# A change to a kernel

A Trainium2 kernel in raw Bass. Each change is traced through the code before it is run; then its result is given, and at the end why.

## The inputs

From the reference program:

~~~python
kernel_name = 'mk_macaron_d1_jaxref_r8_f149ac'
_drawn_inputs = setup_inputs
def setup_inputs(seed: int=0):
    np.random.seed(seed)
    _w = jnp.asarray
    def _L0_attn_setup():
        import jax, jax.numpy as jnp
        import numpy as np
        H = 512
        D = H // 4
        key = jax.random.key(seed)
        k1, k2, k3, k4, k5 = jax.random.split(key, 5)
        x = jax.random.normal(k1, (4, 512, H), dtype=jnp.float32)
        s_in = 1.0 / np.sqrt(H)
        Wqkv = jax.random.normal(k2, (H, 3 * D), dtype=jnp.float32) * s_in
        bqkv = jax.random.normal(k3, (3 * D,), dtype=jnp.float32) * 0.01
        Wo = jax.random.normal(k4, (D, H), dtype=jnp.float32) * (1.0 / np.sqrt(D))
        bo = jax.random.normal(k5, (H,), dtype=jnp.float32) * 0.01
        return {'x': x, 'Wqkv': Wqkv, 'bqkv': bqkv, 'Wo': Wo, 'bo': bo}
    _L0_attn_in = _L0_attn_setup()
    def _L0_ffn_setup():
        import jax, jax.numpy as jnp
        import numpy as np
        TOP_K = 2
        key = jax.random.key(seed)
        k0, k1, k2 = jax.random.split(key, 3)
        B, S, D, H, E = (4, 256, 512, 512, 8)
        sc = 1.0 / np.sqrt(D).astype(np.float32)
        x = jax.random.normal(k0, (B, S, D), dtype=jnp.float32)
        W_gate = jax.random.normal(k1, (D, E), dtype=jnp.float32) * sc
        b_gate = jnp.zeros((E,), dtype=jnp.float32)
        W_e = jax.random.normal(k2, (E, D, H), dtype=jnp.float32) * sc
        b_e = jnp.zeros((E, H), dtype=jnp.float32)
        return {'x': x, 'W_gate': W_gate, 'b_gate': b_gate, 'W_e': W_e, 'b_e': b_e}
    _L0_ffn_in = _L0_ffn_setup()
    _d = {'L0_attn_x': _L0_attn_in['x'], 'L0_attn_Wqkv': _L0_attn_in['Wqkv'], 'L0_attn_bqkv': _L0_attn_in['bqkv'], 'L0_attn_Wo': _L0_attn_in['Wo'], 'L0_attn_bo': _L0_attn_in['bo'], 'L0_ffn_W_gate': _L0_ffn_in['W_gate'], 'L0_ffn_b_gate': _L0_ffn_in['b_gate'], 'L0_ffn_W_e': _L0_ffn_in['W_e'], 'L0_ffn_b_e': _L0_ffn_in['b_e']}
    _x0 = _d['L0_attn_x']
    _d['L0_attn_x'] = jax.random.normal(jax.random.fold_in(jax.random.key(seed), 1), (4, 256, 512), dtype=_x0.dtype)
    del _x0
    return _d
def setup_inputs(seed=0):
    import zlib
    import numpy as np
    out = dict(_drawn_inputs(seed))
    spreads = {'L0_ffn_b_gate': (0.0, 0.1), 'L0_ffn_b_e': (0.0, 0.1)}
    factors = {'L0_attn_bqkv': 2.964, 'L0_attn_bo': 4.171}
    for name, (base, spread) in spreads.items():
        noise = np.random.default_rng([zlib.crc32(name.encode()), seed]).standard_normal(out[name].shape)
        drawn = base * np.exp(spread * noise) if base else spread * noise
        out[name] = jnp.asarray(drawn.astype(out[name].dtype))
    for name, factor in factors.items():
        out[name] = (out[name] * factor).astype(out[name].dtype)
    return out
~~~

## The kernel

This version passes the check below. Parts that the changes do not touch are left out, as marked.

~~~python
from contextlib import ExitStack
import concourse.bass as bass
from concourse import mybir
P = 128
ALU = mybir.AluOpType
ACT = mybir.ActivationFunctionType
F32 = mybir.dt.float32
F32R = mybir.dt.float32r
BF16 = mybir.dt.bfloat16
I32 = mybir.dt.int32
U32 = mybir.dt.uint32
AX_X = mybir.AxisListType.X
EPS = 1e-5
TOP_K = 2
def macaron_kernel(nc, x_in, w_qkv, b_qkv, w_o, b_o, w_gate, b_gate, w_e, b_e, out):
    B, S, H = x_in.shape
    E, _, HO = w_e.shape
    D = w_o.shape[0]
    T = B * S
    NT = T // P
    NC = H // P
    TB = S // P
    J = NT * TOP_K
    NS = T * TOP_K // P + E - 1
    WE = NC * H
    SCALE = float(D) ** -0.5
    HALF_MEAN = 0.5 / TOP_K
    NO_PAIR = 2 * TOP_K * T
# ... lines 29 to 32 left out
    with ExitStack() as ctx:
        def sb(name, shape, dt=F32, at=ctx):
            return at.enter_context(nc.sbuf_tensor(name, shape, dt))
        def psum(name, shape):
            return ctx.enter_context(nc.psum_tensor(name, shape, F32))
        def sem(name):
            return ctx.enter_context(nc.semaphore(name))
        xn_dram = [nc.dram_tensor(f"xn_dram{f}", [T, H], F32, kind="Internal") for f in range(2)]
        z_dram = [nc.dram_tensor(f"z_dram{f}", [TOP_K * T, H], F32, kind="Internal") for f in range(2)]
        XN = 4
        XG = 4
        YB = 4
        ZB = 2
        ZT = 6
        RAW = 3
        x = sb("x", [P, NT, H])
        whi = sb("whi", [P, E * WE], F32R)
        wlo = sb("wlo", [P, E * WE], F32R)
        be_bc = sb("be_bc", [P, E * H])
        wqkv = sb("wqkv", [P, NC, 3 * D])
        wo = sb("wo", [P, H])
        wg = sb("wg", [P, NC, E])
        bg_bc = sb("bg_bc", [P, E])
        bo_bc = sb("bo_bc", [P, H])
        bv_bc = sb("bv_bc", [P, D])
        bqk = sb("bqk", [P, 2])
        stats = sb("stats", [P, XN, 6])
        mv = sb("mv", [P, XN, 2])
        var_eps = sb("var_eps", [P, XN])
        rstd = sb("rstd", [P, XN])
        neg_half = sb("neg_half", [P, TB])
        logit = sb("logit", [P, TB, E])
        top = sb("top", [P, TB, 8])
        topi = sb("topi", [P, TB, 8], U32)
        topf = sb("topf", [P, TB, TOP_K])
        onehot = sb("onehot", [P, NT, TOP_K, E], BF16)
        ident = sb("ident", [P, P])
        before = sb("before", [P, P], BF16)
# ... lines 71 to 76 left out
        part_id = sb("part_id", [P, 1])
        place_id = sb("place_id", [P, J])
        zeros_e = sb("zeros_e", [P, E])
        above = sb("above", [P, E, NT])
        ntile = sb("ntile", [P, E])
        incl = sb("incl", [P, E])
        excl = sb("excl", [P, E])
        slot_e = sb("slot_e", [P, NT, E])
        picked = sb("picked", [P, NT, TOP_K, E])
        slot = sb("slot", [P, J])
        slot_u = sb("slot_u", [P, J], U32)
        slot_bits = sb("slot_bits", [P, J], U32)
# ... lines 89 to 97 left out
        pinv = sb("pinv", [P, TB])
        with ExitStack() as shared:
            xn = sb("xn", [P, XN, H], at=shared)
            xt_gate = sb("xt_gate", [P, 2, H], at=shared)
            with ExitStack() as part:
                mark = sb("mark", [P, 2, J, NS], BF16, at=part)
                in_tile = sb("in_tile", [P, J, NS], at=part)
                passed = sb("passed", [1, NS, E], at=part)
                row_hot = sb("row_hot", [P, J, P], BF16, at=part)
                raw = sb("raw", [P, RAW, WE // 2], at=part)
            with ExitStack() as part:
                z_att = sb("z_att", [P, ZB, TOP_K, H], at=part)
                xt_att = sb("xt_att", [P, NC, S], at=part)
# ... lines 111 to 123 left out
        ZR = [z_att, z_end]
        tp_ps = [psum(f"tp_ps{i}", [P, 512]) for i in range(2)]
# ... lines 126 to 129 left out
        g_ps = psum("g_ps", [P, 512])
        rk_ps = psum("rk_ps", [P, 512])
        y_ps = [y0_ps, qk_ps]
        gate_ps = g_ps[:, 0:TB * E].rearrange("p (t e) -> p t e", e=E)
        rank = rk_ps[:, 0:(NT + 1) * E].rearrange("p (t e) -> p t e", e=E)
        list_ps = g_ps[:, 0:NS]
        CONSTS = 11
        ATT_LOADS = 5
        x_in_sem = [sem(f"x_loaded{b}") for b in range(B)]
        gate_in = sem("gate_weights_loaded")
        be_in = sem("be_loaded")
        raw_in = [sem(f"raw_loaded{s}") for s in range(RAW)]
        att_in = sem("attention_weights_loaded")
        const_made = sem("const_made")
        const_step = sem("const_step")
        be_done = sem("be_done")
        be_copied = sem("be_copied")
        hi_made = sem("hi_made")
        lo_made_dve = sem("lo_made_dve")
        lo_made_pool = sem("lo_made_pool")
        dve_step = sem("dve_step")
        var_made = sem("var_made")
        rstd_made = sem("rstd_made")
        xn_made = sem("xn_made")
        xn_stored = [sem(f"xn_stored{s}") for s in range(XN)]
        tp_full = sem("tp_full")
        tp_copied = sem("tp_copied")
        gate_done = sem("gate_done")
        logit_read = sem("logit_read")
        onehot_made = sem("onehot_made")
        rank_done = sem("rank_done")
        slots_made = sem("slots_made")
# ... lines 162 to 190 left out
        def of(kind, b):
            return [(kind, i) for i in range(TB * b, TB * (b + 1))]
        uses = [u for b in range(B) for u in of("g0", b)] + [("exp0", t) for t in range(NS)]
        uses += of("att", 0)
        norms = [u for b in range(B) for u in of("g0", b)] + of("att", 0) + of("att", 1)
# ... lines 196 to 198 left out
        uses += of("g1", B - 1) + [("exp1", t) for t in range(NS)]
        use_no = {u: n for n, u in enumerate(uses)}
        norm_no = {u: n for n, u in enumerate(norms)}
        def stores_from(s, upto):
            return sum(1 for n in range(upto) if n % XN == s and norms[n][0] != "att")
        DVE_HALVES = [3, 6, 9, 12, 15]
        POOL_HALVES = [n for n in range(2 * E) if n not in DVE_HALVES]
        def lo_made(n):
            if n in DVE_HALVES:
                return lo_made_dve, DVE_HALVES.index(n) + 1
            return lo_made_pool, POOL_HALVES.index(n) + 1
        def half(w, n):
            return w[:, n * (WE // 2):(n + 1) * (WE // 2)]
        def split_lo(eng, n, done):
            eng.wait_ge(hi_made, n + 1)
            eng.tensor_tensor(half(wlo, n), raw[:, n % RAW, :], half(whi, n).bitcast(F32),
                              ALU.subtract).then_inc(done, 1)
        HEAD, STEP = 2, 4
        LOOPS = (NS - 1 - HEAD) // STEP
        REST = HEAD + LOOPS * STEP
# ... lines 219 to 222 left out
        def _(sp):
            for b in range(B):
                sp.dma_start(x[:, TB * b:TB * (b + 1), :],
                             x_rows[b * S:(b + 1) * S, :].rearrange("(t p) h -> p t h", p=P)
                             ).then_inc(x_in_sem[b], 16)
            for n in range(2 * E):
                if n >= RAW:
                    sp.wait_ge(*lo_made(n - RAW))
                rows = w_e[n // 2].rearrange("(c p) h -> p c h", p=P)
                sp.dma_start(raw[:, n % RAW, :].rearrange("p (c h) -> p c h", h=H),
                             rows[:, NC // 2 * (n % 2):NC // 2 * (n % 2 + 1), :]
                             ).then_inc(raw_in[n % RAW], 16)
            sp.dma_start(wqkv[:], w_qkv.rearrange("(c p) n -> p c n", p=P)).then_inc(att_in, 16)
            sp.dma_start(wo[:], w_o).then_inc(att_in, 16)
            def load_z(f, i):
                ring = (ZB, ZT)[f]
                if i == 0:
                    for s in range(YB):
                        sp.wait_ge(scattered[s], 16 * (f + 1) * slot_uses(YB, s))
                if i >= ring:
                    sp.wait_ge(x_ffn, f * NT + i - ring + 1)
                sp.dma_start(ZR[f][:, i % ring, :, :],
                             z_dram[f].rearrange("(k t p) h -> t p k h", k=TOP_K, p=P)[i]
                             ).then_inc(z_in[f][i % ring], 16)
            for i in range(NT):
                load_z(0, i)
            for i in range(min(ZT, NT)):
                load_z(1, i)
            for i in range(NT):
                sp.wait_ge(x_ffn, NT + i + 1)
                sp.dma_start(out_rows[i * P:(i + 1) * P, :], x[:, i, :]).then_inc(out_stored, 16)
                if i + ZT < NT:
                    load_z(1, i + ZT)
            sp.wait_ge(out_stored, 16 * NT)
        @block.gpsimd
        def _(pool):
            steps = [0]
            def link(ins):
                steps[0] += 1
                ins.then_inc(const_step, 1)
                pool.wait_ge(const_step, steps[0])
# ... lines 264 to 271 left out
            pool.affine_select(out=before[:], in_=ones[:], compare_op=ALU.is_gt, fill=0.0, base=0,
                               pattern=[[1, P]], channel_multiplier=-1).then_inc(const_made, 1)
            pool.iota(iota_r[:], pattern=[[1, P]], base=0, channel_multiplier=0,
                      allow_small_or_imprecise_dtypes=True).then_inc(const_made, 1)
            pool.iota(iota_t[:], pattern=[[1, NS]], base=0, channel_multiplier=0,
                      allow_small_or_imprecise_dtypes=True).then_inc(const_made, 1)
            pool.iota(thresh[:], pattern=[[0, E], [P, NT]], base=0, channel_multiplier=0,
                      allow_small_or_imprecise_dtypes=True).then_inc(const_made, 1)
            pool.iota(part_id[:], pattern=[[0, 1]], base=0, channel_multiplier=1,
                      allow_small_or_imprecise_dtypes=True).then_inc(const_made, 1)
            pool.iota(place_id[:].rearrange("p (t k) -> p t k", k=TOP_K), pattern=[[P, NT], [T, TOP_K]],
                      base=-NO_PAIR, channel_multiplier=0,
                      allow_small_or_imprecise_dtypes=True).then_inc(const_made, 1)
            pool.memset(zeros_e[:], 0.0).then_inc(const_made, 1)
            pool.wait_ge(const_made, CONSTS)
            def deviations(kind, b):
                n = norm_no[(kind, TB * b)]
                s = n % XN
                pool.wait_ge(var_made, n // TB + 1)
                if n >= XN:
                    pool.wait_ge(xn_made, n - XN + TB)
                pool.tensor_tensor(rstd[:, s:s + TB], var_eps[:, s:s + TB], neg_half[:], ALU.pow
                                   ).then_inc(rstd_made, 1)
            def gather(f, t):
                if t >= XG:
                    pool.wait_ge(tp_full, use_no[(f"exp{f}", t - XG)] + 1)
                pool.indirect_dma_start(
                    out=xg[:, t % XG, :], out_offset=None, in_=xn_dram[f][:, :],
                    in_offset=bass.IndirectOffsetOnAxis(ap=tok[:, t:t + 1], axis=0)
                ).then_inc(gathered[t % XG], 16)
# ... lines 302 to 306 left out
                ).then_inc(scattered[t % YB], 16)
            def experts(f):
                pool.wait_ge(tok_made, f + 1)
                for s in range(XN):
                    pool.wait_ge(xn_stored[s], 16 * stores_from(s, len(norms) if f else NT))
                for t in range(XG):
                    gather(f, t)
                for t in range(NS):
                    if t + XG < NS:
                        gather(f, t + XG)
                    scatter(f, t)
            def sum_z(i):
                pool.wait_ge(z_in[0][i % ZB], 16 * (i // ZB + 1))
                z = ZR[0][:, i % ZB, :, :]
                pool.tensor_tensor(z[:, 0, :], z[:, 0, :], z[:, 1, :], ALU.add).then_inc(z_summed, 1)
            def add_bo(b):
                for i in range(TB * b, TB * (b + 1)):
                    pool.wait_ge(xn_made, norm_no[("att", i)] + 1)
                    pool.tensor_tensor(x[:, i, :], x[:, i, :], bo_bc[:], ALU.add).then_inc(bo_added, 1)
            def attention_input(b):
                for i in range(TB * b, TB * (b + 1)):
                    sum_z(i)
                deviations("att", b)
            todo = list(POOL_HALVES)
            for b in range(B):
                deviations("g0", b)
                for n in todo[:2]:
                    split_lo(pool, n, lo_made_pool)
                todo = todo[2:]
            for n in todo:
                split_lo(pool, n, lo_made_pool)
            experts(0)
            pool.wait_ge(att_in, 16 * ATT_LOADS)
# ... lines 340 to 350 left out
        def _(act):
            act.dma_start(be_bc[0:1, :], b_e.rearrange("(a e) h -> a (e h)", a=1)).then_inc(be_in, 16)
            act.dma_start(wg[:], w_gate.rearrange("(c p) e -> p c e", p=P)).then_inc(gate_in, 16)
            act.dma_start(bg_bc[:], b_gate.partition_broadcast(P)).then_inc(gate_in, 16)
            def copy_be(e):
                act.wait_ge(be_done, e + 1)
                act.activation(be_bc[:, e * H:(e + 1) * H], y_ps[e % 2][:], ACT.Copy).then_inc(be_copied, 1)
            def split_hi(n):
                act.wait_ge(raw_in[n % RAW], 16 * (n // RAW + 1))
                act.activation(half(whi, n), raw[:, n % RAW, :], ACT.Copy).then_inc(hi_made, 1)
            def store_xn(f, i):
                m = norm_no[(f"g{f}", i)]
                act.wait_ge(xn_made, m + 1)
                act.dma_start(xn_dram[f][i * P:(i + 1) * P, :], xn[:, m % XN, :]
                              ).then_inc(xn_stored[m % XN], 16)
            def copy_gate(f, b):
                for i in range(TB * b, TB * (b + 1)):
                    n = use_no[(f"g{f}", i)]
                    store_xn(f, i)
                    if f * B + b:
                        act.wait_ge(gate_done, f * B + b)
                    act.wait_ge(tp_full, n + 1)
                    act.activation(xt_gate[:, i % 2, :], tp_ps[n % 2][:], ACT.Copy).then_inc(tp_copied, 1)
            def copy_att(b):
                for i in range(TB * b, TB * (b + 1)):
                    n = use_no[("att", i)]
                    if b:
                        act.wait_ge(v_done, b)
                    act.wait_ge(tp_full, n + 1)
                    act.activation(xt_att[:, :, (i % TB) * P:(i % TB + 1) * P],
                                   tp_ps[n % 2][:].rearrange("p (c t) -> p c t", c=NC),
                                   ACT.Copy).then_inc(tp_copied, 1)
            def experts(f):
                n0 = use_no[(f"exp{f}", 0)]
                def hi_rows(t, full, done):
                    act.wait_ge(tp_full, full)
                    if done is not None:
                        act.wait_ge(exp_done, done)
                    act.activation(xt_hi[:, t % 2, :], tp_ps[(n0 + t) % 2][:], ACT.Copy
                                   ).then_inc(tp_copied, 1)
                def relu(t, made, sent):
                    act.wait_ge(ypre_made, made)
                    if sent is not None:
                        act.wait_ge(scattered[t % YB], sent)
                    act.activation(yrow[:, t % YB, :], ypre[:, t % 2, :], ACT.Relu,
                                   scale=HALF_MEAN).then_inc(yrow_made, 1)
                def sent(t):
                    return 16 * (f * slot_uses(YB, t % YB) + t // YB)
                def tile(t):
                    if t + 1 < NS:
                        hi_rows(t + 1, n0 + t + 2, f * NS + t or None)
                    relu(t, f * NS + t + 1, sent(t) or None)
                hi_rows(0, n0 + 1, None)
                for t in range(HEAD + STEP):
                    tile(t)
                with act.Fori(1, LOOPS) as r:
                    for j in range(STEP):
                        t = HEAD + j
                        hi_rows(t + 1, r * STEP + (n0 + t + 2), r * STEP + (f * NS + t))
                        relu(t, r * STEP + (f * NS + t + 1), r * (16 * STEP // YB) + sent(t))
                for t in range(REST, NS):
                    tile(t)
            def copy_qk(b):
                act.wait_ge(qk_done, b + 1)
                if b:
                    act.wait_ge(score_done, b)
                for j in range(2):
                    act.activation(qk[:, j, :], qk_ps[:, j * S:(j + 1) * S], ACT.Identity,
                                   bias=bqk[:, j:j + 1]).then_inc(qk_copied, 1)
            def softmax(b):
                act.wait_ge(nmax_made, b + 1)
# ... lines 422 to 426 left out
                                   bias=nmax[:, q:q + 1], scale=SCALE,
                                   accum_out=psumrow[:, q:q + 1]).then_inc(prob_made, 1)
            halves = list(range(2 * E))
            for e in range(4):
                copy_be(e)
            for b in range(B):
                copy_gate(0, b)
                for n in halves[:(2, 3, 3, 8)[b]]:
                    split_hi(n)
                halves = halves[(2, 3, 3, 8)[b]:]
                if b == 1:
                    for e in range(4, E):
                        copy_be(e)
            act.dma_start(bqk[:], b_qkv[0:2 * D].rearrange("(j d) -> d j", j=2),
                          allow_slow_non_contiguous=True).then_inc(att_in, 16)
            act.dma_start(bv_bc[:], b_qkv[2 * D:3 * D].partition_broadcast(P)).then_inc(att_in, 16)
            act.dma_start(bo_bc[:], b_o.partition_broadcast(P)).then_inc(att_in, 16)
            experts(0)
            act.wait_ge(att_in, 16 * ATT_LOADS)
            copy_att(0)
            copy_qk(0)
            for b in range(B):
                softmax(b)
                if b + 1 < B:
                    copy_att(b + 1)
                if b >= 1:
                    copy_gate(1, b - 1)
                if b + 1 < B:
                    copy_qk(b + 1)
                act.wait_ge(pt_done, b + 1)
                if b:
# ... lines 458 to 460 left out
                act.wait_ge(ot_done, b + 1)
                act.activation(ot, vo_ps[:, 0:S], ACT.Copy).then_inc(ot_copied, 1)
            copy_gate(1, B - 1)
            experts(1)
        @block.tensor
        def _(pe):
            def broadcast_be(e):
                if e >= 2:
                    pe.wait_ge(be_copied, e - 1)
                pe.matmul(y_ps[e % 2][:], ones_row[:], be_bc[0:1, e * H:(e + 1) * H],
                          start=True, stop=True).then_inc(be_done, 1)
            def transpose_xn(kind, b):
                for i in range(TB * b, TB * (b + 1)):
                    n, m = use_no[(kind, i)], norm_no[(kind, i)]
                    pe.wait_ge(xn_made, m + 1)
                    if n >= 2:
                        if n - 2 in exp_uses:
                            pe.wait_ge(xt_made, exp_uses[n - 2] + 1)
                        else:
                            pe.wait_ge(tp_copied, n - 1)
                    for c in range(NC):
                        last = pe.transpose(tp_ps[n % 2][:, c * P:(c + 1) * P],
                                            xn[:, m % XN, c * P:(c + 1) * P], ident[:])
                    last.then_inc(tp_full, 1)
            exp_uses = {n: int(kind[-1]) * NS + t for n, (kind, t) in enumerate(uses) if kind[:3] == "exp"}
            def gate(f, b):
                pe.wait_ge(tp_copied, use_no[(f"g{f}", TB * (b + 1) - 1)] + 1)
                if f * B + b:
                    pe.wait_ge(logit_read, f * B + b)
                for i in range(TB):
                    for c in range(NC):
                        last = pe.matmul(gate_ps[:, i, :], xt_gate[:, i, c * P:(c + 1) * P], wg[:, c, :],
                                         start=(c == 0), stop=(c == NC - 1))
                last.then_inc(gate_done, 1)
            def count(f, b):
                pe.wait_ge(onehot_made, f * B + b + 1)
                if f and b == 0:
                    pe.wait_ge(slots_made, 1)
                for i in range(TB * b, TB * (b + 1)):
                    for k in range(TOP_K):
                        pe.matmul(rank[:, i, :], before[:], onehot[:, i, k, :],
                                  start=(i == 0 and k == 0), stop=False, skip_group_check=True)
                        rest = onehot[:, i, k, :].unsqueeze(1).broadcast_to([P, NT - i, E])
                        last = pe.matmul(rank[:, i + 1:NT + 1, :], ones[:], rest,
                                         start=False, stop=(i == NT - 1 and k == TOP_K - 1),
                                         skip_group_check=True)
                if b == B - 1:
                    last.then_inc(rank_done, 1)
            def token_list(f):
                pe.wait_ge(mark_made, f + 1)
                for j in range(J):
                    pe.wait_ge(row_hot_made, f * J + j + 1)
                    for a in range(2):
                        last = pe.matmul(list_ps, row_hot[:, j, :], mark[:, a, j, :],
                                         start=(j == 0 and a == 0), stop=(j == J - 1 and a == 1))
                last.then_inc(list_done, 1)
# ... lines 517 to 590 left out
            def transpose_prob(b):
                pe.wait_ge(prob_made, TB * (b + 1))
                for k in range(TB):
                    for q in range(TB):
                        last = pe.transpose(sp_ps[:, k * S + q * P:k * S + (q + 1) * P],
                                            prob[:, q, k * P:(k + 1) * P], ident[:])
                last.then_inc(pt_done, 1)
            def mix_v(b):
                pe.wait_ge(pt_copied, b + 1)
                pe.wait_ge(v_made, min(b + 2, B))
                for k in range(TB):
                    last = pe.matmul(vo_ps[:, 0:S], v_ring[b % 2][:, k, :], pt[:, k, :],
                                     start=(k == 0), stop=(k == TB - 1))
                last.then_inc(ot_done, 1)
            def project_out(b):
                pe.wait_ge(ot_copied, b + 1)
                for q in range(TB):
# ... lines 608 to 610 left out
                    pe.matmul(y0_ps[:], ot[:, q * P:(q + 1) * P], wo[:], start=True, stop=True
                              ).then_inc(wo_done, 1)
            pe.wait_ge(const_made, CONSTS)
            pe.wait_ge(be_in, 16)
            for e in range(4):
                broadcast_be(e)
            pe.wait_ge(gate_in, 32)
            transpose_xn("g0", 0)
            for b in range(B):
                if b + 1 < B:
                    transpose_xn("g0", b + 1)
                gate(0, b)
                if b:
                    count(0, b - 1)
                if b == 1:
                    for e in range(4, E):
                        broadcast_be(e)
            count(0, B - 1)
            token_list(0)
            experts(0)
            pe.wait_ge(att_in, 16 * ATT_LOADS)
# ... lines 632 to 634 left out
            for b in range(B):
# ... lines 636 to 641 left out
                    project_qk(b + 1)
                if b >= 1:
                    gate(1, b - 1)
                transpose_prob(b)
                if b + 1 < B:
                    project_v(b + 1)
                mix_v(b)
                if b >= 1:
                    count(1, b - 1)
                project_out(b)
            transpose_xn("g1", B - 1)
            gate(1, B - 1)
            count(1, B - 1)
            token_list(1)
            experts(1)
        @block.vector
        def _(dve):
            steps = [0]
            def step(ins):
                steps[0] += 1
                ins.then_inc(dve_step, 1)
                return steps[0]
            def link(ins):
                dve.wait_ge(dve_step, step(ins))
            def moments(kind, b):
                n = norm_no[(kind, TB * b)]
                s = n % XN
                read = [step(dve.bn_stats(stats[:, s + i, :], x[:, TB * b + i, :])) for i in range(TB)]
                for i in range(TB):
                    dve.wait_ge(dve_step, read[i])
                    last = step(dve.bn_aggr(mv[:, s + i, :], stats[:, s + i, :]))
                dve.wait_ge(dve_step, last)
                if n >= XN:
                    dve.wait_ge(rstd_made, (n - XN) // TB + 1)
                dve.tensor_scalar(var_eps[:, s:s + TB], mv[:, s:s + TB, 1], EPS, None,
                                  ALU.add).then_inc(var_made, 1)
            def normalise(kind, b):
                for i in range(TB * b, TB * (b + 1)):
                    n = norm_no[(kind, i)]
                    s = n % XN
                    if n >= XN:
                        dve.wait_ge(tp_full, use_no[norms[n - XN]] + 1)
                        if stores_from(s, n):
                            dve.wait_ge(xn_stored[s], 16 * stores_from(s, n))
                    dve.wait_ge(rstd_made, n // TB + 1)
                    dve.tensor_scalar(xn[:, s, :], x[:, i, :], mv[:, s, 0:1], rstd[:, s:s + 1],
                                      ALU.subtract, ALU.mult).then_inc(xn_made, 1)
            def choose(f, b):
                m = f * B + b
                dve.wait_ge(gate_done, m + 1)
                dve.tensor_tensor(logit[:], gate_ps, bg_bc[:].unsqueeze(1).broadcast_to([P, TB, E]),
                                  ALU.add).then_inc(logit_read, 1)
                dve.wait_ge(logit_read, m + 1)
                tops = [step(dve.max(top[:, i, :], logit[:, i, :])) for i in range(TB)]
                for i in range(TB):
                    dve.wait_ge(dve_step, tops[i])
                    last = step(dve.max_index(topi[:, i, :], top[:, i, :], logit[:, i, :]))
                dve.wait_ge(dve_step, last)
                link(dve.tensor_copy(topf[:], topi[:, :, 0:TOP_K]))
                dve.tensor_tensor(onehot[:, TB * b:TB * (b + 1), :, :],
                                  iota_e[:].unsqueeze(1).unsqueeze(1).broadcast_to([P, TB, TOP_K, E]),
                                  topf[:].unsqueeze(3).broadcast_to([P, TB, TOP_K, E]),
                                  ALU.is_equal).then_inc(onehot_made, 1)
# ... lines 705 to 739 left out
            def experts(f):
                n0 = use_no[(f"exp{f}", 0)]
                def lo_rows(t, copied):
                    dve.wait_ge(tp_copied, copied)
                    dve.tensor_tensor(xt_lo[:, t % 2, :], tp_ps[(n0 + t) % 2][:],
                                      xt_hi[:, t % 2, :].bitcast(F32), ALU.subtract).then_inc(xt_made, 1)
                def bias(t, tile_no, done, used):
                    e = dve.value_load(eid[0:1, bass.ds(tile_no, 1)], min_val=0, max_val=E - 1)
                    dve.wait_ge(exp_done, done)
                    if used is not None:
                        dve.wait_ge(yrow_made, used)
                    dve.tensor_tensor(ypre[:, t % 2, :], y_ps[t % 2][:],
                                      be_bc[:, bass.ds(e * H, H)], ALU.add).then_inc(ypre_made, 1)
                def tile(t):
                    if t + 1 < NS:
                        lo_rows(t + 1, n0 + t + 2)
                    bias(t, t, f * NS + t + 1, f * NS + t - 1 if f or t >= 2 else None)
                dve.wait_ge(eid_made, f + 1)
                lo_rows(0, n0 + 1)
                for t in range(HEAD):
                    tile(t)
                with dve.Fori(0, LOOPS) as r:
                    for j in range(STEP):
                        t = HEAD + j
                        lo_rows(t + 1, r * STEP + (n0 + t + 2))
                        bias(t, r * STEP + t, r * STEP + (f * NS + t + 1), r * STEP + (f * NS + t - 1))
                for t in range(REST, NS):
                    tile(t)
# ... lines 768 to 787 left out
                dve.tensor_tensor(v_ring[b % 2][:], vo_ps[:, 0:TB * D].rearrange("p (t d) -> p t d", t=TB),
                                  bv_bc[:].unsqueeze(1).broadcast_to([P, TB, D]), ALU.add
                                  ).then_inc(v_made, 1)
            dve.wait_ge(const_made, CONSTS)
            dve.wait_ge(x_in_sem[0], 16)
            moments("g0", 0)
            todo = list(DVE_HALVES)
            for b in range(B):
                if b + 1 < B:
                    dve.wait_ge(x_in_sem[b + 1], 16)
                    moments("g0", b + 1)
                normalise("g0", b)
                if b == 1:
                    dve.wait_ge(gate_in, 32)
                if b:
                    choose(0, b - 1)
                    split_lo(dve, todo.pop(0), lo_made_dve)
            choose(0, B - 1)
            while todo:
                split_lo(dve, todo.pop(0), lo_made_dve)
            route(0)
# ... lines 809 to 841 left out
_INS = ['L0_attn_x', 'L0_attn_Wqkv', 'L0_attn_bqkv', 'L0_attn_Wo', 'L0_attn_bo',
        'L0_ffn_W_gate', 'L0_ffn_b_gate', 'L0_ffn_W_e', 'L0_ffn_b_e']
def kernel(**inputs):
# ... lines 845 to 850 left out
    for name in _INS:
        a = _np.ascontiguousarray(inputs[name])
        arrays[f"in_{name}_dram"] = a
        args.append(nc.dram_tensor(f"in_{name}_dram", a.shape, _mybir.dt.from_np(a.dtype),
                                   kind="ExternalInput").ap())
    out = nc.dram_tensor("out_0_dram", inputs['L0_attn_x'].shape, _mybir.dt.float32,
# ... lines 857 to 861 left out
~~~

## The check

Each version is built for the chip and then run in the instruction-level simulator with its race detector on. The run must end, and the outputs must be finite and agree with the reference within bounds. A version can fail by a data race, a semaphore race, a deadlock, NaN or inf, wrong values, a read of memory that it has not written, or a refusal by the build. The simulator fills memory that was never written with NaN and refuses most reads of bytes that still belong to an earlier tile. The race detector takes semaphore waits and drains, with what follows from them, as order. Queue order serves between TensorE's matmuls and transposes, except in the row-tile case below; on another engine it does not order a compute instruction's write after an earlier compute instruction's read, whatever the distance. It also counts as data races, when nothing orders them, two engines on one PSUM bank and 32-partition quadrant, reads included; two matmuls from different row tiles of one tiling mode into one bank and quadrant; and two Pool instructions in which different Q7 cores both read or both write the same 16 partitions, the cores being counted from each operand's start partition. A wait on an engine's compute instruction covers its earlier compute instructions. Most reads of SBUF or PSUM bytes last written under another tensor's name are refused, padding included.

## Change 1, to the kernel above

~~~diff
--- before.py
+++ after.py
@@ -44,24 +44,26 @@
         YB = 4
         ZB = 2
         ZT = 6
-        RAW = 3
+        MR = 8
         x = sb("x", [P, NT, H])
         whi = sb("whi", [P, E * WE], F32R)
+        with ExitStack() as loading:
+            raw = sb("raw", [P, E * WE], at=loading)
         wlo = sb("wlo", [P, E * WE], F32R)
         be_bc = sb("be_bc", [P, E * H])
         wqkv = sb("wqkv", [P, NC, 3 * D])
         wo = sb("wo", [P, H])
         wg = sb("wg", [P, NC, E])
-        bg_bc = sb("bg_bc", [P, E])
+        bg = sb("bg", [E, 1])
         bo_bc = sb("bo_bc", [P, H])
         bv_bc = sb("bv_bc", [P, D])
         bqk = sb("bqk", [P, 2])
-        stats = sb("stats", [P, XN, 6])
-        mv = sb("mv", [P, XN, 2])
-        var_eps = sb("var_eps", [P, XN])
-        rstd = sb("rstd", [P, XN])
+        stats = sb("stats", [P, MR, 6])
+        mv = sb("mv", [P, MR, 2])
+        var_eps = sb("var_eps", [P, MR])
+        rstd = sb("rstd", [P, MR])
         neg_half = sb("neg_half", [P, TB])
-        logit = sb("logit", [P, TB, E])
+        logit_t = sb("logit_t", [E, S])
         top = sb("top", [P, TB, 8])
         topi = sb("topi", [P, TB, 8], U32)
         topf = sb("topf", [P, TB, TOP_K])
@@ -77,12 +79,9 @@
         part_id = sb("part_id", [P, 1])
         place_id = sb("place_id", [P, J])
         zeros_e = sb("zeros_e", [P, E])
-        above = sb("above", [P, E, NT])
         ntile = sb("ntile", [P, E])
         incl = sb("incl", [P, E])
         excl = sb("excl", [P, E])
-        slot_e = sb("slot_e", [P, NT, E])
-        picked = sb("picked", [P, NT, TOP_K, E])
         slot = sb("slot", [P, J])
         slot_u = sb("slot_u", [P, J], U32)
         slot_bits = sb("slot_bits", [P, J], U32)
@@ -98,13 +97,16 @@
         pinv = sb("pinv", [P, TB])
         with ExitStack() as shared:
             xn = sb("xn", [P, XN, H], at=shared)
-            xt_gate = sb("xt_gate", [P, 2, H], at=shared)
+            xt_gate = sb("xt_gate", [P, NC, S], at=shared)
             with ExitStack() as part:
                 mark = sb("mark", [P, 2, J, NS], BF16, at=part)
+                above = sb("above", [P, E, NT], at=part)
+                slot_e = sb("slot_e", [P, NT, E], at=part)
+                picked = sb("picked", [P, NT, TOP_K, E], at=part)
                 in_tile = sb("in_tile", [P, J, NS], at=part)
                 passed = sb("passed", [1, NS, E], at=part)
                 row_hot = sb("row_hot", [P, J, P], BF16, at=part)
-                raw = sb("raw", [P, RAW, WE // 2], at=part)
+                xn_more = sb("xn_more", [P, NT - XN, H], at=part)
             with ExitStack() as part:
                 z_att = sb("z_att", [P, ZB, TOP_K, H], at=part)
                 xt_att = sb("xt_att", [P, NC, S], at=part)
@@ -130,7 +132,8 @@
         g_ps = psum("g_ps", [P, 512])
         rk_ps = psum("rk_ps", [P, 512])
         y_ps = [y0_ps, qk_ps]
-        gate_ps = g_ps[:, 0:TB * E].rearrange("p (t e) -> p t e", e=E)
+        gate_ps = g_ps[0:E, 0:S]
+        logit_ps = g_ps[:, S:S + TB * E].rearrange("p (t e) -> p t e", e=E)
         rank = rk_ps[:, 0:(NT + 1) * E].rearrange("p (t e) -> p t e", e=E)
         list_ps = g_ps[:, 0:NS]
         CONSTS = 11
@@ -138,7 +141,7 @@
         x_in_sem = [sem(f"x_loaded{b}") for b in range(B)]
         gate_in = sem("gate_weights_loaded")
         be_in = sem("be_loaded")
-        raw_in = [sem(f"raw_loaded{s}") for s in range(RAW)]
+        raw_in = [sem(f"raw_loaded{n}") for n in range(2 * E)]
         att_in = sem("attention_weights_loaded")
         const_made = sem("const_made")
         const_step = sem("const_step")
@@ -151,10 +154,12 @@
         var_made = sem("var_made")
         rstd_made = sem("rstd_made")
         xn_made = sem("xn_made")
-        xn_stored = [sem(f"xn_stored{s}") for s in range(XN)]
+        xn_stored = [sem(f"xn_stored{s}") for s in range(NT)]
         tp_full = sem("tp_full")
         tp_copied = sem("tp_copied")
         gate_done = sem("gate_done")
+        gate_copied = sem("gate_copied")
+        logit_done = sem("logit_done")
         logit_read = sem("logit_read")
         onehot_made = sem("onehot_made")
         rank_done = sem("rank_done")
@@ -199,19 +204,23 @@
         uses += of("g1", B - 1) + [("exp1", t) for t in range(NS)]
         use_no = {u: n for n, u in enumerate(uses)}
         norm_no = {u: n for n, u in enumerate(norms)}
+        def xn_slot(n):
+            return n if n < NT else n % XN
+        def xn_at(n):
+            s = xn_slot(n)
+            return xn[:, s, :] if s < XN else xn_more[:, s - XN, :]
+        def last_in_slot(n):
+            return next((m for m in range(n - 1, -1, -1) if xn_slot(m) == xn_slot(n)), None)
         def stores_from(s, upto):
-            return sum(1 for n in range(upto) if n % XN == s and norms[n][0] != "att")
-        DVE_HALVES = [3, 6, 9, 12, 15]
+            return sum(1 for n in range(upto) if xn_slot(n) == s and norms[n][0] != "att")
+        AHEAD = 4
+        DVE_HALVES = [1, 3, 5, 7, 9, 11, 13, 15]
         POOL_HALVES = [n for n in range(2 * E) if n not in DVE_HALVES]
-        def lo_made(n):
-            if n in DVE_HALVES:
-                return lo_made_dve, DVE_HALVES.index(n) + 1
-            return lo_made_pool, POOL_HALVES.index(n) + 1
         def half(w, n):
             return w[:, n * (WE // 2):(n + 1) * (WE // 2)]
         def split_lo(eng, n, done):
             eng.wait_ge(hi_made, n + 1)
-            eng.tensor_tensor(half(wlo, n), raw[:, n % RAW, :], half(whi, n).bitcast(F32),
+            eng.tensor_tensor(half(wlo, n), half(raw, n), half(whi, n).bitcast(F32),
                               ALU.subtract).then_inc(done, 1)
         HEAD, STEP = 2, 4
         LOOPS = (NS - 1 - HEAD) // STEP
@@ -226,12 +235,12 @@
                              x_rows[b * S:(b + 1) * S, :].rearrange("(t p) h -> p t h", p=P)
                              ).then_inc(x_in_sem[b], 16)
             for n in range(2 * E):
-                if n >= RAW:
-                    sp.wait_ge(*lo_made(n - RAW))
+                if n >= AHEAD:
+                    sp.wait_ge(hi_made, n - AHEAD + 1)
                 rows = w_e[n // 2].rearrange("(c p) h -> p c h", p=P)
-                sp.dma_start(raw[:, n % RAW, :].rearrange("p (c h) -> p c h", h=H),
+                sp.dma_start(half(raw, n).rearrange("p (c h) -> p c h", h=H),
                              rows[:, NC // 2 * (n % 2):NC // 2 * (n % 2 + 1), :]
-                             ).then_inc(raw_in[n % RAW], 16)
+                             ).then_inc(raw_in[n], 16)
             sp.dma_start(wqkv[:], w_qkv.rearrange("(c p) n -> p c n", p=P)).then_inc(att_in, 16)
             sp.dma_start(wo[:], w_o).then_inc(att_in, 16)
             def load_z(f, i):
@@ -283,13 +292,12 @@
                       base=-NO_PAIR, channel_multiplier=0,
                       allow_small_or_imprecise_dtypes=True).then_inc(const_made, 1)
             pool.memset(zeros_e[:], 0.0).then_inc(const_made, 1)
-            pool.wait_ge(const_made, CONSTS)
             def deviations(kind, b):
                 n = norm_no[(kind, TB * b)]
-                s = n % XN
+                s = n % MR
                 pool.wait_ge(var_made, n // TB + 1)
-                if n >= XN:
-                    pool.wait_ge(xn_made, n - XN + TB)
+                if n >= MR:
+                    pool.wait_ge(xn_made, n - MR + TB)
                 pool.tensor_tensor(rstd[:, s:s + TB], var_eps[:, s:s + TB], neg_half[:], ALU.pow
                                    ).then_inc(rstd_made, 1)
             def gather(f, t):
@@ -307,7 +315,7 @@
                 ).then_inc(scattered[t % YB], 16)
             def experts(f):
                 pool.wait_ge(tok_made, f + 1)
-                for s in range(XN):
+                for s in range(NT):
                     pool.wait_ge(xn_stored[s], 16 * stores_from(s, len(norms) if f else NT))
                 for t in range(XG):
                     gather(f, t)
@@ -327,13 +335,9 @@
                 for i in range(TB * b, TB * (b + 1)):
                     sum_z(i)
                 deviations("att", b)
-            todo = list(POOL_HALVES)
             for b in range(B):
                 deviations("g0", b)
-                for n in todo[:2]:
-                    split_lo(pool, n, lo_made_pool)
-                todo = todo[2:]
-            for n in todo:
+            for n in POOL_HALVES:
                 split_lo(pool, n, lo_made_pool)
             experts(0)
             pool.wait_ge(att_in, 16 * ATT_LOADS)
@@ -351,18 +355,19 @@
         def _(act):
             act.dma_start(be_bc[0:1, :], b_e.rearrange("(a e) h -> a (e h)", a=1)).then_inc(be_in, 16)
             act.dma_start(wg[:], w_gate.rearrange("(c p) e -> p c e", p=P)).then_inc(gate_in, 16)
-            act.dma_start(bg_bc[:], b_gate.partition_broadcast(P)).then_inc(gate_in, 16)
+            act.dma_start(bg[:], b_gate.rearrange("(e a) -> e a", a=1),
+                          allow_slow_non_contiguous=True).then_inc(gate_in, 16)
             def copy_be(e):
                 act.wait_ge(be_done, e + 1)
                 act.activation(be_bc[:, e * H:(e + 1) * H], y_ps[e % 2][:], ACT.Copy).then_inc(be_copied, 1)
             def split_hi(n):
-                act.wait_ge(raw_in[n % RAW], 16 * (n // RAW + 1))
-                act.activation(half(whi, n), raw[:, n % RAW, :], ACT.Copy).then_inc(hi_made, 1)
+                act.wait_ge(raw_in[n], 16)
+                act.activation(half(whi, n), half(raw, n), ACT.Copy).then_inc(hi_made, 1)
             def store_xn(f, i):
                 m = norm_no[(f"g{f}", i)]
                 act.wait_ge(xn_made, m + 1)
-                act.dma_start(xn_dram[f][i * P:(i + 1) * P, :], xn[:, m % XN, :]
-                              ).then_inc(xn_stored[m % XN], 16)
+                act.dma_start(xn_dram[f][i * P:(i + 1) * P, :], xn_at(m)
+                              ).then_inc(xn_stored[xn_slot(m)], 16)
             def copy_gate(f, b):
                 for i in range(TB * b, TB * (b + 1)):
                     n = use_no[(f"g{f}", i)]
@@ -370,7 +375,15 @@
                     if f * B + b:
                         act.wait_ge(gate_done, f * B + b)
                     act.wait_ge(tp_full, n + 1)
-                    act.activation(xt_gate[:, i % 2, :], tp_ps[n % 2][:], ACT.Copy).then_inc(tp_copied, 1)
+                    act.activation(xt_gate[:, :, (i % TB) * P:(i % TB + 1) * P],
+                                   tp_ps[n % 2][:].rearrange("p (c t) -> p c t", c=NC),
+                                   ACT.Copy).then_inc(tp_copied, 1)
+            def copy_logits(f, b):
+                m = f * B + b
+                act.wait_ge(gate_done, m + 1)
+                if m:
+                    act.wait_ge(logit_done, m)
+                act.activation(logit_t[:], gate_ps, ACT.Identity, bias=bg[:]).then_inc(gate_copied, 1)
             def copy_att(b):
                 for i in range(TB * b, TB * (b + 1)):
                     n = use_no[("att", i)]
@@ -427,16 +440,17 @@
                                    bias=nmax[:, q:q + 1], scale=SCALE,
                                    accum_out=psumrow[:, q:q + 1]).then_inc(prob_made, 1)
             halves = list(range(2 * E))
-            for e in range(4):
-                copy_be(e)
+            act.wait_ge(gate_in, 32)
             for b in range(B):
                 copy_gate(0, b)
-                for n in halves[:(2, 3, 3, 8)[b]]:
-                    split_hi(n)
-                halves = halves[(2, 3, 3, 8)[b]:]
-                if b == 1:
-                    for e in range(4, E):
-                        copy_be(e)
+                if b:
+                    copy_logits(0, b - 1)
+                    split_hi(halves.pop(0))
+            copy_logits(0, B - 1)
+            while halves:
+                split_hi(halves.pop(0))
+                if len(halves) < E:
+                    copy_be(E - 1 - len(halves))
             act.dma_start(bqk[:], b_qkv[0:2 * D].rearrange("(j d) -> d j", j=2),
                           allow_slow_non_contiguous=True).then_inc(att_in, 16)
             act.dma_start(bv_bc[:], b_qkv[2 * D:3 * D].partition_broadcast(P)).then_inc(att_in, 16)
@@ -451,6 +465,7 @@
                     copy_att(b + 1)
                 if b >= 1:
                     copy_gate(1, b - 1)
+                    copy_logits(1, b - 1)
                 if b + 1 < B:
                     copy_qk(b + 1)
                 act.wait_ge(pt_done, b + 1)
@@ -461,6 +476,7 @@
                 act.wait_ge(ot_done, b + 1)
                 act.activation(ot, vo_ps[:, 0:S], ACT.Copy).then_inc(ot_copied, 1)
             copy_gate(1, B - 1)
+            copy_logits(1, B - 1)
             experts(1)
         @block.tensor
         def _(pe):
@@ -480,18 +496,22 @@
                             pe.wait_ge(tp_copied, n - 1)
                     for c in range(NC):
                         last = pe.transpose(tp_ps[n % 2][:, c * P:(c + 1) * P],
-                                            xn[:, m % XN, c * P:(c + 1) * P], ident[:])
+                                            xn_at(m)[:, c * P:(c + 1) * P], ident[:])
                     last.then_inc(tp_full, 1)
             exp_uses = {n: int(kind[-1]) * NS + t for n, (kind, t) in enumerate(uses) if kind[:3] == "exp"}
             def gate(f, b):
                 pe.wait_ge(tp_copied, use_no[(f"g{f}", TB * (b + 1) - 1)] + 1)
                 if f * B + b:
                     pe.wait_ge(logit_read, f * B + b)
+                for c in range(NC):
+                    last = pe.matmul(gate_ps, wg[:, c, :], xt_gate[:, c, :],
+                                     start=(c == 0), stop=(c == NC - 1))
+                last.then_inc(gate_done, 1)
+            def transpose_logits(f, b):
+                pe.wait_ge(gate_copied, f * B + b + 1)
                 for i in range(TB):
-                    for c in range(NC):
-                        last = pe.matmul(gate_ps[:, i, :], xt_gate[:, i, c * P:(c + 1) * P], wg[:, c, :],
-                                         start=(c == 0), stop=(c == NC - 1))
-                last.then_inc(gate_done, 1)
+                    last = pe.transpose(logit_ps[:, i, :], logit_t[:, i * P:(i + 1) * P], ident[0:E, 0:E])
+                last.then_inc(logit_done, 1)
             def count(f, b):
                 pe.wait_ge(onehot_made, f * B + b + 1)
                 if f and b == 0:
@@ -611,21 +631,19 @@
                     pe.matmul(y0_ps[:], ot[:, q * P:(q + 1) * P], wo[:], start=True, stop=True
                               ).then_inc(wo_done, 1)
             pe.wait_ge(const_made, CONSTS)
-            pe.wait_ge(be_in, 16)
-            for e in range(4):
-                broadcast_be(e)
+            transpose_xn("g0", 0)
             pe.wait_ge(gate_in, 32)
-            transpose_xn("g0", 0)
+            gate(0, 0)
             for b in range(B):
                 if b + 1 < B:
                     transpose_xn("g0", b + 1)
-                gate(0, b)
-                if b:
-                    count(0, b - 1)
-                if b == 1:
-                    for e in range(4, E):
-                        broadcast_be(e)
-            count(0, B - 1)
+                transpose_logits(0, b)
+                if b + 1 < B:
+                    gate(0, b + 1)
+                count(0, b)
+            pe.wait_ge(be_in, 16)
+            for e in range(E):
+                broadcast_be(e)
             token_list(0)
             experts(0)
             pe.wait_ge(att_in, 16 * ATT_LOADS)
@@ -642,6 +660,7 @@
                     project_qk(b + 1)
                 if b >= 1:
                     gate(1, b - 1)
+                    transpose_logits(1, b - 1)
                 transpose_prob(b)
                 if b + 1 < B:
                     project_v(b + 1)
@@ -651,6 +670,7 @@
                 project_out(b)
             transpose_xn("g1", B - 1)
             gate(1, B - 1)
+            transpose_logits(1, B - 1)
             count(1, B - 1)
             token_list(1)
             experts(1)
@@ -665,38 +685,38 @@
                 dve.wait_ge(dve_step, step(ins))
             def moments(kind, b):
                 n = norm_no[(kind, TB * b)]
-                s = n % XN
+                s = n % MR
                 read = [step(dve.bn_stats(stats[:, s + i, :], x[:, TB * b + i, :])) for i in range(TB)]
                 for i in range(TB):
                     dve.wait_ge(dve_step, read[i])
                     last = step(dve.bn_aggr(mv[:, s + i, :], stats[:, s + i, :]))
                 dve.wait_ge(dve_step, last)
-                if n >= XN:
-                    dve.wait_ge(rstd_made, (n - XN) // TB + 1)
+                if n >= MR:
+                    dve.wait_ge(rstd_made, (n - MR) // TB + 1)
                 dve.tensor_scalar(var_eps[:, s:s + TB], mv[:, s:s + TB, 1], EPS, None,
                                   ALU.add).then_inc(var_made, 1)
             def normalise(kind, b):
                 for i in range(TB * b, TB * (b + 1)):
                     n = norm_no[(kind, i)]
-                    s = n % XN
-                    if n >= XN:
-                        dve.wait_ge(tp_full, use_no[norms[n - XN]] + 1)
-                        if stores_from(s, n):
-                            dve.wait_ge(xn_stored[s], 16 * stores_from(s, n))
+                    s = n % MR
+                    if last_in_slot(n) is not None:
+                        dve.wait_ge(tp_full, use_no[norms[last_in_slot(n)]] + 1)
+                        if stores_from(xn_slot(n), n):
+                            dve.wait_ge(xn_stored[xn_slot(n)], 16 * stores_from(xn_slot(n), n))
                     dve.wait_ge(rstd_made, n // TB + 1)
-                    dve.tensor_scalar(xn[:, s, :], x[:, i, :], mv[:, s, 0:1], rstd[:, s:s + 1],
+                    dve.tensor_scalar(xn_at(n), x[:, i, :], mv[:, s, 0:1], rstd[:, s:s + 1],
                                       ALU.subtract, ALU.mult).then_inc(xn_made, 1)
             def choose(f, b):
                 m = f * B + b
-                dve.wait_ge(gate_done, m + 1)
-                dve.tensor_tensor(logit[:], gate_ps, bg_bc[:].unsqueeze(1).broadcast_to([P, TB, E]),
-                                  ALU.add).then_inc(logit_read, 1)
-                dve.wait_ge(logit_read, m + 1)
-                tops = [step(dve.max(top[:, i, :], logit[:, i, :])) for i in range(TB)]
+                dve.wait_ge(logit_done, m + 1)
+                tops = [step(dve.max(top[:, i, :], logit_ps[:, i, :])) for i in range(TB)]
                 for i in range(TB):
                     dve.wait_ge(dve_step, tops[i])
-                    last = step(dve.max_index(topi[:, i, :], top[:, i, :], logit[:, i, :]))
-                dve.wait_ge(dve_step, last)
+                    last = dve.max_index(topi[:, i, :], top[:, i, :], logit_ps[:, i, :])
+                    if i + 1 < TB:
+                        step(last)
+                last.then_inc(logit_read, 1)
+                dve.wait_ge(logit_read, m + 1)
                 link(dve.tensor_copy(topf[:], topi[:, :, 0:TOP_K]))
                 dve.tensor_tensor(onehot[:, TB * b:TB * (b + 1), :, :],
                                   iota_e[:].unsqueeze(1).unsqueeze(1).broadcast_to([P, TB, TOP_K, E]),
@@ -788,21 +808,17 @@
                 dve.tensor_tensor(v_ring[b % 2][:], vo_ps[:, 0:TB * D].rearrange("p (t d) -> p t d", t=TB),
                                   bv_bc[:].unsqueeze(1).broadcast_to([P, TB, D]), ALU.add
                                   ).then_inc(v_made, 1)
+            for b in range(B):
+                dve.wait_ge(x_in_sem[b], 16)
+                moments("g0", b)
+                if b:
+                    normalise("g0", b - 1)
+            normalise("g0", B - 1)
             dve.wait_ge(const_made, CONSTS)
-            dve.wait_ge(x_in_sem[0], 16)
-            moments("g0", 0)
             todo = list(DVE_HALVES)
             for b in range(B):
-                if b + 1 < B:
-                    dve.wait_ge(x_in_sem[b + 1], 16)
-                    moments("g0", b + 1)
-                normalise("g0", b)
-                if b == 1:
-                    dve.wait_ge(gate_in, 32)
-                if b:
-                    choose(0, b - 1)
-                    split_lo(dve, todo.pop(0), lo_made_dve)
-            choose(0, B - 1)
+                choose(0, b)
+                split_lo(dve, todo.pop(0), lo_made_dve)
             while todo:
                 split_lo(dve, todo.pop(0), lo_made_dve)
             route(0)
~~~

### Trace

1. Hunks in order.
- Allocation: `raw` becomes a full [P, E*WE] F32 buffer whose stack closes before `wlo`. `bg` [E,1], `logit_t` [E,S] and `xn_more` are new. `stats/mv/var_eps/rstd` go to 8 slots. `above/slot_e/picked` move into the first part.
- PSUM: `gate_ps` is g_ps[0:8, 0:256], and `logit_ps` is g_ps[:, 256:272].
- Semaphores: `raw_in` per half, `xn_stored` per 8 slots, `gate_copied` and `logit_done` are new.
- Helpers: `xn_slot`, `xn_at`, `last_in_slot`, `AHEAD` = 4, and odd `DVE_HALVES`.
- SP: raw loads wait on `hi_made` instead of `lo_made`.
- Pool: the `const_made` wait is gone, and the low halves come after all deviations.
- ACT: `copy_logits` is new, with a new order of `split_hi` and `copy_be`.
- PE: transposed gate, `transpose_logits`, and `broadcast_be` moved late.
- DVE: all g0 moments and normalises come first, then a loop of `choose` and `split_lo`.

2. Space. B=4, S=256, H=512, E=8, NT=8, NC=4, J=16, NS=23, WE=2048. `raw` and `wlo` are both 65536 B and start after `whi`, so `wlo` reuses `raw`. Outside the parts: logit_t adds 1024-64, the statistics add 160, bg saves 28, and the three moved tensors save 1024, so the net is +68 B. In the first part 12288 B go while 8192+1024 arrive. `xt_gate` stays at 4096 B. Growth is negligible.

3. Does `wlo` over `raw` corrupt data? `split_lo` reads half(raw, n) and half(whi, n) and writes half(wlo, n) at the same addresses, element for element. ACT read half n of raw before `hi_made` n+1, and the split waits for that. Other halves are disjoint. The load of half n never meets a `wlo` write, because the write follows raw_in[n] through `hi_made`. Later readers use `wlo` under its own name. Clean.

4. Is the xn ring right? Norms 0..7 take slots 0..7 (4..7 in xn_more). Norm 8 takes slot 0, and last_in_slot(8) = 0, so DVE waits for that transpose's tp_full and 16 on xn_stored[0]. `store_xn` indexes the same slot. Pool waits on all eight before gathering, which also frees xn_more for buffers that share its bytes.

5. Statistics: moments n=8 writes slot 0 and waits rstd_made (8-8)//2+1 = 1 before var_eps. Pool waits xn_made 2 before rewriting rstd[0:2]. The mv read of normalise(0) is covered by the `dve_step` waits in `choose`. Closed.

6. Pool constants: `deviations` reads `neg_half`, and `pool.wait_ge(const_made, CONSTS)` is removed. The write of neg_half is not printed. If a later `link(...)` wait covers it, it is ordered; otherwise only queue order stands between. DVE's first `var_made` no longer follows `const_made`, so it supplies no order. The lines printed leave this open as a possible race.

7. Bank g_ps: PE gate(m) writes it, and ACT reads after `gate_done` m+1. PE `transpose_logits` waits `gate_copied` m+1, and DVE reads after `logit_done` m+1. PE gate(m+1) waits `logit_read` m+1. The accesses alternate strictly, with no two engines at once. The gate matmul is K=128, M=8, N=256 in one bank. The transposes take [8,128] with an 8x8 identity to [128,8]. `max` and `max_index` each take one PSUM input of 8 elements. These are legal, and the bias bg [8,1] matches 8 output partitions.

8. That strict alternation links gate(b+1) to `choose(0, b)`. Does the new DVE interleaving respect it? The DVE loop unrolls with todo = [1,3,5,...]:
- choose(0,0), split_lo(1) waiting hi_made 2;
- choose(0,1), split_lo(3) waiting hi_made 4;
- choose(0,2), split_lo(5) waiting hi_made 6.

ACT unrolls as follows:
- b=0: copy_gate(0,0), no split.
- b=1: copy_gate(0,1), copy_logits(0,0), split_hi(0), so hi_made 1.
- b=2: copy_gate(0,2), copy_logits(0,1), split_hi(1), so hi_made 2.
- b=3: copy_gate(0,3), copy_logits(0,2), split_hi(2), so hi_made 3.
- Then copy_logits(0,3), and only afterwards split_hi(3), which gives hi_made 4.

9. First trips: PE does transpose_xn 0 and gate(0,0), then transpose_xn 1 (tp_copied 1 and 2 are given by copy_gate(0,0)). ACT copy_gate(0,1) gets gate_done 1, then copy_logits(0,0) raises gate_copied to 1. transpose_logits(0,0) gives logit_done 1, and choose(0,0) gives logit_read 1. gate(0,1) runs and gives gate_done 2, and count(0,0) has its onehot. Meanwhile DVE sits in split_lo(1) until hi_made 2.

10. Middle trip: PE transposes pair 2, and ACT does copy_gate(0,2), copy_logits(0,1), split_hi(1). hi_made is 2 and DVE goes on. choose(0,1) gives logit_read 2 and onehot_made 2, so gate(0,2) and count(0,1) run and gate_done is 3. DVE is now at split_lo(3), waiting for hi_made 4.

11. Next trip: PE transposes pair 3, and ACT runs copy_gate(0,3) with gate_done 3, then copy_logits(0,2), giving gate_copied 3. split_hi(2) gives hi_made 3. ACT enters copy_logits(0,3), whose line is `act.wait_ge(gate_done, m + 1)`, i.e. 4. PE runs transpose_logits(0,2), giving logit_done 3, then meets gate(0,3): `pe.wait_ge(logit_read, f * B + b)`, i.e. 3.
The third logit_read comes only from choose(0,2), which is behind split_lo(3) on the in-order DVE queue. That split waits hi_made 4, which only split_hi(3) can supply, behind copy_logits(0,3) on ACT. The circle is ACT -> PE -> DVE -> ACT.

12. Can any other increment break it? `hi_made` is raised only in `split_hi`, `logit_read` only in `choose`, and `gate_done` only in `gate`. SP loads halves 0..3 without a wait, so data is not missing. Pool waits on hi_made only, and for half 4 it needs 5. No escape exists.

13. Remaining places: broadcast_be writes be_bc row 0 copies late, after be_in; PE never gets there. The unseen parts of `route` and `experts` also lie behind the stall.

14. Weighing: the wait circle in step 11 depends on no timing and is met on every schedule, in the first gate phase. The neg_half question is only possible and rests on unprinted lines. The forecast is a hang: ACT at gate_done 4, PE at logit_read 3, DVE at hi_made 4.

Verdict before the run: it deadlocks (chance of passing: 2 in 100).

### Result

The version deadlocked.

~~~text
DeadlockException: Deadlock detected!
simulate(): machine quiescent with 58 timeline(s) still parked — deadlock:
  core 0 I-1133: parked on SemWait { wait: SyncWait { sync_type: semaphore, id: 147, ant_name: Some("logit_read"), wait_mode: sem_ge_imm, wait_value: Some(3), wait_reg: None }, receive_overhead_ns: 29 }
  core 0 I-167: parked on SemWait { wait: SyncWait { sync_type: semaphore, id: 127, ant_name: Some("hi_made"), wait_mode: sem_ge_imm, wait_value: Some(5), wait_reg: None }, receive_overhead_ns: 35 }
~~~

## Why change 1 failed

Another version passed the same check. Against the failing version:

~~~diff
--- before.py
+++ after.py
@@ -446,6 +446,7 @@
                 if b:
                     copy_logits(0, b - 1)
                     split_hi(halves.pop(0))
+                    split_hi(halves.pop(0))
             copy_logits(0, B - 1)
             while halves:
                 split_hi(halves.pop(0))
~~~

Deadlock across three in-order queues. ACT calls `split_hi(halves.pop(0))` once per `b` from 1 to 3, so `hi_made` is 3 when it enters `copy_logits(0, B - 1)`, which waits for `gate_done` 4. PE's `gate(0, 3)` waits for `logit_read` 3, the wait the message prints. That increment comes from `choose(0, 2)` on DVE, which stands behind `split_lo(dve, 3, ...)` and its wait for `hi_made` 4. Only the fourth `split_hi`, behind ACT's wait, raises it. The printed wait for `hi_made` 5 is likely Pool's `split_lo` of half 4, a bystander; SP's load of half 7 would wait for 4.

The added second `split_hi` gives `hi_made` 4 after `copy_logits(0, 1)` and 6 after `copy_logits(0, 2)`. The counts that halves 3 and 5 need on DVE, 4 and 6, are then raised before ACT enters the wait in `copy_logits(0, B - 1)`, though DVE may still wait a while for them. That cures the cycle.

The earlier kernel also placed DVE splits between `choose` calls. There ACT had made 5 halves by `b` 1 and 8 by `b` 2, enough for halves 3 and 6.

The rule comes from the code: a wait holds everything behind it on its queue, and no other instruction raises these counts. The Trainium skill's "Debugging Trainium Hangs" lists unsatisfiable semaphore waits as a cause of hangs, so a chip would hang too (not run).

The trace in hindsight. Step 11 decided it, on the counts from steps 8 to 10, and step 12 ruled out another source.

Step 13 is false: "broadcast_be writes be_bc row 0 copies". It reads `be_bc[0:1, ...]` and writes `y_ps`; `copy_be` on ACT writes `be_bc`. This does not touch the finding.

The pass of the near version settles, for the checker, the `neg_half` doubt of step 6: that version also lacks Pool's `const_made` wait and no race was reported. The lines writing `neg_half` are left out, so what orders them stays unseen. The same pass bears out steps 2 to 5 and 7, as far as the check reaches.

To carry over. When work is moved between phases on several in-order queues, unroll each queue and check at every wait that the count it needs is raised before the producing engine enters a wait that depends on this one.
